# A change to a kernel

A Trainium2 kernel in raw Bass. Each change is traced through the code before it is run; then its result is given, and at the end why.

## The inputs

From the reference program:

~~~python
kernel_name = 'mk_gps_d1_gnn_r8_977a46'
~~~

The reference program's inputs, by name, type and shape:

~~~text
x: float32 [6250, 256]
src: int32 [206250]
dst: int32 [206250]
L0_gnn_W: float32 [4, 256, 64]
L0_gnn_att_src: float32 [4, 64]
L0_gnn_att_dst: float32 [4, 64]
L0_gnn_bias: float32 [256]
L0_mix_t: float32 [4]
L0_mix_w_qkv: float32 [256, 384]
L0_mix_mem_kv: float32 [2, 4, 32, 4]
L0_mix_w_out: float32 [128, 256]
L0_mix_b_out: float32 [256]
L0_mix_g_out: float32 [256]
L0_mix_g_pre: float32 [256]
L0_ffn_gamma: float32 [256]
L0_ffn_beta: float32 [256]
L0_ffn_Wr: float32 [256, 8]
L0_ffn_br: float32 [8]
L0_ffn_W1: float32 [8, 256, 512]
L0_ffn_b1: float32 [8, 512]
L0_ffn_W2: float32 [8, 512, 256]
L0_ffn_b2: float32 [8, 256]
~~~

## The kernel

This version passes the check below. Parts that the changes do not touch are left out, as marked.

~~~python
from contextlib import ExitStack
import concourse.bass as bass
from concourse import mybir
ALU = mybir.AluOpType
ACT = mybir.ActivationFunctionType
AX = mybir.AxisListType
F32 = mybir.dt.float32
I32 = mybir.dt.int32
P = 128
N_NODES = 6250
DIM = 256
TILES = -(-N_NODES // P)
N_PAD = TILES * P
# ... lines 14 to 22 left out
SUB = 4
BLOCK = SUB * P
BLOCKS = -(-N_EDGES // BLOCK)
WIN = 32
ACC_C = N_PAD // WIN + 1
# ... lines 28 to 54 left out
class Own:
    def __init__(self, eng, sem):
        self.eng, self.sem, self.base, self.k = eng, sem, 0, 0
    def step(self, ins):
        ins.then_inc(self.sem, 1)
        self.k += 1
        return ins
    def wait(self):
        self.eng.wait_ge(self.sem, self.base + self.k)
    def do(self, ins):
        self.step(ins)
        self.wait()
def bcast(ap, axis, n):
    v = ap.unsqueeze(axis)
    shape = list(v.shape)
    shape[axis] = n
    return v.to_broadcast(shape)
def at(n, size=1):
    return bass.ds(n * size, size)
def gps_layer(nc, x, xT, src, dst, firsts, g_W, g_asrc, g_adst, g_bias, w_qkv, mem_kv, w_out, b_out, g_out, g_pre,
# ... lines 75 to 80 left out
    run_rows = nc.dram_tensor("run_rows", [GT * SLOT, MROW], F32)
    ctx = ExitStack()
    with ctx:
        def sb(name, shape, dt=F32, stack=ctx):
            return stack.enter_context(nc.sbuf_tensor(name, shape, dt))
        acc = sb("acc", [P, ACC_C * HC + TILES * DIM])
        region = sb("region", [P, REGION])
# ... lines 88 to 92 left out
        before = sb("before", [P, P])
# ... lines 94 to 111 left out
        dve_steps = Own(None, ctx.enter_context(nc.semaphore("dve_steps")))
        with ExitStack() as mix_ctx:
            src_idx = sb("src_idx", [P, (BLOCKS + 2) * SUB], I32, mix_ctx)[:, :]
            dst_raw = sb("dst_raw", [P, BLOCKS * SUB], I32, mix_ctx)[:, :]
            drep = sb("drep", [P, ACC_C * 8], stack=mix_ctx)[:, :].rearrange("p (c f) -> p c f", f=8)
            bm = sb("bm", [P, SUB * 8], stack=mix_ctx)[:, :].rearrange("p (j c) -> p j c", j=SUB)
# ... lines 118 to 128 left out
    own.do(dve.scalar_tensor_tensor(out=tmp[:, :], in0=tmp[:, :], scalar=0.25, in1=tmp[:, :], op0=ALU.mult, op1=ALU.mult))
def join_variances(dve, own, st, mv, tmp):
    own.do(dve.tensor_tensor(mv[:, :, 1], st[:, :, 2], st[:, :, 5], ALU.add))
    own.do(dve.scalar_tensor_tensor(out=mv[:, :, 1], in0=mv[:, :, 1], scalar=1.0 / DIM, in1=tmp[:, :],
                                    op0=ALU.mult, op1=ALU.add))
# ... lines 134 to 142 left out
def row_semaphores(nc, ctx, tag):
    return {n: ctx.enter_context(nc.semaphore(f"{tag}_{n}")) for n in ROW_SEMS}
# ... lines 145 to 160 left out
def rows_part(g, sems, ps):
    acc, ident, ones, valid, w_self = (g[k] for k in ("acc", "ident", "ones", "valid", "w_self"))
    table, base_rows, out, expert_in = (g[k] for k in ("table", "base_rows", "out", "expert_in"))
    before, token, rank, mask_et, wr, brow, affine, eps2, taken = (g[k] for k in (
        "before", "token", "rank", "mask_et", "wr", "brow", "affine", "eps2", "taken"))
    ticks, slots, mask_te, spot, cap, run_rows = (g[k] for k in ("ticks", "slots", "mask_te", "spot", "cap", "run_rows"))
    acc3 = acc[:, 0:ACC_C * HC].rearrange("p (c f) -> p c f", f=HC)
    AW = G_HEADS * HC
    E = EXPERTS
    rows_at = [ACC_C * HC]
    def carve(size, dt=F32):
        v = acc[:, rows_at[0]:rows_at[0] + size]
        rows_at[0] += size
        assert rows_at[0] <= ACC_C * HC + ROWS_SIZE, rows_at[0] - ACC_C * HC
        return v if dt == F32 else v.bitcast(dt)
# ... lines 176 to 240 left out
    def send_runs(sp, r, q):
# ... lines 242 to 248 left out
        for e in range(2 * part_of, 2 * part_of + 2):
            v = sp.value_load(run_at[0:1, j * E + e:j * E + e + 1], min_val=0, max_val=N_PAD * 512 + 511)
            to = expert_in[e * CAP:(e + 1) * CAP, :][bass.ds(v >> 9, P), :]
            sp.dma_start(to.rearrange("(a b) c -> a (b c)", a=16),
                         run_rows[j * SLOT:(j + 1) * SLOT, :][bass.ds(v & 511, P), :].rearrange("(a b) c -> a (b c)", a=16)).then_inc(landed.sem, 16)
# ... lines 254 to 257 left out
    def scatter(pool, r, j):
        rows = P if r.first + j < TILES - 1 else LAST
        for c in range(2):
            pool.indirect_dma_start(
                out=expert_in[:, :], out_offset=bass.IndirectOffsetOnAxis(ap=place[0:rows, c, j:j + 1], axis=0),
# ... lines 263 to 283 left out
    def scalar(act, r, u):
        n = r.gt
        if u in TILE_STEPS if r.spread else u == 4:
# ... lines 287 to 290 left out
            for j in [TILE_STEPS.index(u)] if r.spread else range(n):
                for h in range(G_HEADS):
                    w = (r.first + j) * G_HEADS + h
                    m = act.activation(h_all[:, j, h * HC:(h + 1) * HC], h_all[:, j, h * HC:(h + 1) * HC], ACT.Identity,
                                       scale=w_self[:, w:w + 1])
            if u in (4, TILE_STEPS[-1]):
                m.then_inc(dev_ready, 1)
        elif u in (5.3, 5.6, 6) and (r.spread or u == 6):
            if u == 5.3 or not r.spread:
                act.wait_ge(var_ready, 2 * r.k + 1)
            for j in range(n)[slice(*THIRDS[(5.3, 5.6, 6).index(u)])] if r.spread else range(n):
                for h in range(G_HEADS):
                    m = act.activation(h_all[:, j, h * HC:h * HC + F_HEAD], h_all[:, j, h * HC:h * HC + F_HEAD], ACT.Identity,
                                       scale=rl_all[:, j, h:h + 1])
            if u == 6:
                m.then_inc(dev_ready, 1)
        elif u == 10:
            act.wait_ge(var_ready, 2 * r.k + 2)
            act.activation(sdev_all[:, 0:n], mv_all[:, 0:n, 1], ACT.Sqrt, bias=eps2[:, 0:1], scale=1.0 + LN_EPS).then_inc(dev_ready, 1)
        for j in range(n)[2 * (u - 12):2 * (u - 11)] if u >= 12 else ():
# ... lines 311 to 313 left out
            act.activation(sent_rows[:, j, 0:DIM], x_all[:, j, :], ACT.Identity,
                           bias=shift_all[:, j:j + 1], scale=scale_all[:, j:j + 1]).then_inc(n_ready, 1)
        for j in pair(u, 14, r):
            act.wait_ge(n_ps, pair_end(j, r))
            for c in range(KC):
                m = act.activation(xT[:, j % 2, c * P:(c + 1) * P], ps[3][:, j % 2 * DIM + c * P:j % 2 * DIM + (c + 1) * P],
                                   ACT.Identity, bias=affine[:, 1, c:c + 1], scale=affine[:, 0, c:c + 1])
# ... lines 321 to 325 left out
        if j is not None:
# ... lines 327 to 331 left out
            act.activation(sorted_rows[m % 4][:, c, :], ps[3][:, 0:MROW], ACT.Copy).then_inc(turned_out.sem, 1)
# ... lines 333 to 368 left out
    def pick(dve, own, n, values, k, onehot):
        work, gate = work_all[:, 0:n], gate_all[:, 0:n]
        own.do(dve.tensor_reduce(top[:, k, 0:n], values, AX.X, ALU.max))
        own.do(dve.tensor_tensor(work, values, bcast(top[:, k, 0:n], 2, E), ALU.is_equal))
        own.do(dve.tensor_tensor(work, work, bcast(rank[:, :], 1, n), ALU.mult))
        own.do(dve.tensor_reduce(gate, work, AX.X, ALU.max))
        own.do(dve.tensor_tensor(onehot, bcast(rank[:, :], 1, n), bcast(gate, 2, E), ALU.is_equal))
    def vector(dve, own, r, u):
# ... lines 377 to 381 left out
        scale, shift, sdev, t1, gate = (v[:, 0:n] for v in (scale_all, shift_all, sdev_all, t1_all, gate_all))
        num, base = heads(h_in, HC), heads(x1, F_HEAD)
        if u == 5:
            if r.alone:
                dve.wait_ge(row_in, rows_in_by(r))
                weight = w_self[:, r.first * G_HEADS:(r.first + n) * G_HEADS].rearrange("p (t h) -> p t h", h=G_HEADS)
                own.do(dve.tensor_tensor(num, num, bcast(weight, 3, HC), ALU.mult))
# ... lines 389 to 395 left out
        elif u == 7:
            if r.alone:
                own.do(dve.tensor_tensor(num[:, :, :, 0:F_HEAD], num[:, :, :, 0:F_HEAD], bcast(rl, 3, F_HEAD), ALU.mult))
# ... lines 399 to 402 left out
        elif u == 8:
            for j in range(n):
                own.step(dve.bn_stats(st[:, j, :], x1[:, j, :]))
# ... lines 406 to 409 left out
        elif u == 11:
            dve.wait_ge(dev_ready, 1 if r.alone else 3 * r.k + 3)
            own.do(dve.reciprocal(scale, sdev))
            own.do(dve.scalar_tensor_tensor(out=shift, in0=mv[:, :, 0], scalar=-1.0, in1=scale, op0=ALU.mult, op1=ALU.mult))
            dve.sem_inc(scale_ready, 1)
        elif pair(u, 16, r):
            for j in pair(u, 16, r):
                dve.wait_ge(l_ps, pair_end(j, r))
                m = dve.tensor_tensor(lg[:, j, :], ps[3][:, j % 2 * E:(j % 2 + 1) * E], brow[:, :], ALU.add)
                own.step(m)
# ... lines 420 to 424 left out
        elif u == 30:
# ... lines 426 to 428 left out
            own.do(dve.tensor_tensor(both, both, bcast(valid[:, tile_range], 2, E), ALU.mult))
# ... lines 430 to 432 left out
        elif u == 32:
# ... lines 434 to 440 left out
            own.do(dve.tensor_tensor(pos, pos, bcast(taken[:, :], 1, n), ALU.add))
            if r.turned:
# ... lines 443 to 448 left out
                own.do(dve.tensor_tensor(spot3[0:1], pos[0:1], bcast(cap[0:1, :], 1, n), ALU.subtract))
# ... lines 450 to 493 left out
    def wait(self, eng, n):
        eng.wait_ge(self.sem, self.base + n)
def tile_list(dve, own, g, count, tiles, partial, parts=(0, 1)):
# ... lines 497 to 505 left out
    own.do(dve.tensor_tensor(l3, bcast(upto[:, :], 1, count), bcast(ramp[:, 0:count], 2, E), ALU.is_le))
    own.do(dve.tensor_reduce(sums[:, 0:count], l3, AX.X, ALU.add))
    own.do(dve.tensor_scalar(e_out, sums[:, 0:count], float(E - 1), None, ALU.min))
    own.do(dve.tensor_tensor(l3, l3, bcast(coef[:, :], 1, count), ALU.mult))
    own.do(dve.tensor_reduce(sums[:, 0:count], l3, AX.X, ALU.add))
    own.do(dve.scalar_tensor_tensor(out=sums[:, 0:count], in0=ramp[:, 0:count], scalar=float(MT), in1=sums[:, 0:count],
                                    op0=ALU.mult, op1=ALU.add))
    own.do(dve.scalar_tensor_tensor(out=s_out, in0=done[:, 0:1].to_broadcast([1, count]), scalar=float(MT), in1=sums[:, 0:count],
                                    op0=ALU.mult, op1=ALU.add))
# ... lines 515 to 528 left out
    own.do(dve.scalar_tensor_tensor(out=coef[:, 0:E - 1], in0=done[:, 1:E], scalar=float(MT), in1=coef[:, 0:E - 1],
                                    op0=ALU.mult, op1=ALU.add))
    own.do(dve.scalar_tensor_tensor(out=coef[:, :], in0=done[:, :], scalar=float(-MT), in1=coef[:, :], op0=ALU.mult, op1=ALU.add))
# ... lines 532 to 537 left out
def place_tables(dve, own, g, ps, noted_ps):
# ... lines 539 to 542 left out
    first_slot = bcast(g["cap"][:, :], 2, LISTED)
    own.step(dve.memset(offset, float(ZERO_ROW)))
    own.step(dve.tensor_copy(b3[:, :, 0], g["cap"][:, :]))
    own.do(dve.tensor_copy(noted, ps[:, 0:2 * LISTED * EXPERTS]))
    own.step(dve.scalar_tensor_tensor(out=b3[:, :, 1:], in0=d, scalar=float(MT), in1=first_slot, op0=ALU.mult, op1=ALU.add))
    own.do(dve.tensor_tensor(o3[:, :, 0:LISTED], u, d, ALU.subtract))
    own.do(dve.scalar_tensor_tensor(out=o3[:, :, 0:LISTED], in0=o3[:, :, 0:LISTED], scalar=float(MT), in1=first_slot,
                                    op0=ALU.mult, op1=ALU.subtract))
    own.step(dve.tensor_copy(change[:, 0:1], offset[:, 0:1]))
    own.do(dve.tensor_tensor(change[:, 1:], offset[:, 1:], offset[:, 0:PLACE_STEPS - 1], ALU.subtract))
def place_rows(dve, own, g, i):
    bound, change, passed, inside, y_at = (g["place_buffers"][k] for k in ("bound", "change", "passed", "inside", "y_at"))
    def per_step(v):
        return bcast(bcast(v, 1, GT), 1, 2)
    tile_range = slice(i * GT, (i + 1) * GT)
    s = g["slots"][:, :, tile_range]
    own.do(dve.tensor_tensor(passed, bcast(s, 3, PLACE_STEPS), per_step(bound), ALU.is_ge))
# ... lines 560 to 569 left out
def weigh_rows(dve, own, gates, choice, expert):
    own.wait()
    own.do(dve.scalar_tensor_tensor(out=gates, in0=choice[:, :, 0], scalar=expert, in1=choice[:, :, 2], op0=ALU.is_equal, op1=ALU.mult))
    own.step(dve.tensor_tensor(gates, gates, choice[:, :, 1], ALU.add))
def carried_part(g, sems, added, ps):
# ... lines 575 to 582 left out
    def first_tiles(sp, times):
# ... lines 584 to 587 left out
        for n in range(2):
            v = sp.value_load(g["tile_start"][0:1, n:n + 1], min_val=0, max_val=EXPERTS * CAP + (EXPERTS - 1) * MT)
            xeT_ready.wait(sp, CARRIED - 1 + n)
            sp.dma_start(xe[:, n], expert_in[bass.ds(v, MT), :].rearrange("(b p) d -> p b d", p=P)).then_inc(xe_in[n].sem, 16)
            if n == 0:
                e = sp.value_load(g["tile_expert"][0:1, 0:1], min_val=0, max_val=EXPERTS - 1)
                ye_ready.wait(sp, CARRIED - 1)
                w1, w2 = ws[0][:, 0:KC * FF].rearrange("p (c f) -> p c f", f=FF), ws[0][:, KC * FF:].rearrange("p (c d) -> p c d", d=DIM)
                sp.dma_start(w1, g["W1"][bass.ds(e, 1)].rearrange("o (c p) f -> p (o c) f", p=P)).then_inc(w_in[0].sem, 16)
                sp.dma_start(w2, g["W2"][bass.ds(e, 1)].rearrange("o (c p) d -> p (o c) d", p=P)).then_inc(w_in[0].sem, 16)
# ... lines 598 to 603 left out
    def sync(sp, m, tiles):
# ... lines 605 to 608 left out
        v = sp.value_load(carry_s[0:1, q, m % CARRY:m % CARRY + 1], min_val=0, max_val=EXPERTS * CAP + (EXPERTS - 1) * MT)
# ... lines 610 to 612 left out
        sp.dma_start(xe[:, s], expert_in[bass.ds(v, MT), :].rearrange("(b p) d -> p b d", p=P)).then_inc(xe_in[s].sem, 16)
        e = sp.value_load(carry_e[0:1, q, m % CARRY:m % CARRY + 1], min_val=0, max_val=EXPERTS - 1)
        w1, w2 = ws[s][:, 0:KC * FF].rearrange("p (c f) -> p c f", f=FF), ws[s][:, KC * FF:].rearrange("p (c d) -> p c d", d=DIM)
        sp.dma_start(w1, g["W1"][bass.ds(e, 1)].rearrange("o (c p) f -> p (o c) f", p=P)).then_inc(w_in[s].sem, 16)
        sp.dma_start(w2, g["W2"][bass.ds(e, 1)].rearrange("o (c p) d -> p (o c) d", p=P)).then_inc(w_in[s].sem, 16)
        sp.dma_start(b2s[s], g["b2"][bass.ds(e, 1), :].rearrange("o d -> (o d)").partition_broadcast(P)).then_inc(w_in[s].sem, 16)
# ... lines 619 to 668 left out
    def vector(dve, own, m, v):
        q, s = m // CARRY, m % 2
        if v == 1:
            e = dve.value_load(carry_e[0:1, q, m % CARRY:m % CARRY + 1], min_val=0, max_val=EXPERTS - 1)
# ... lines 673 to 675 left out
            own.step(dve.tensor_copy(b1s[:, m % 4, :], b1T[:, at(e, FC + 1)]))
            own.step(dve.tensor_copy(choice[:, m % 4], xe[:, s, :, DIM + 1:]))
# ... lines 678 to 682 left out
        elif v == 8:
# ... lines 684 to 687 left out
            own.do(dve.tensor_tensor(y, ps[2][:, :].rearrange("p (b d) -> p b d", b=2), bcast(b2s[s], 1, 2), ALU.add))
            dve.tensor_tensor(y, y, bcast(gates[:, m % 4, :], 2, DIM), ALU.mult).then_inc(ye_ready.sem, 1)
    carried.vector = vector
    return carried
def main_stage(nc, g):
    acc, region, ident, ones, valid, spans, w_self, drep, bm, mask_te, spot, run_rows = (g[k] for k in (
        "acc", "region", "ident", "ones", "valid", "spans", "w_self", "drep", "bm", "mask_te", "spot", "run_rows"))
    table, base_rows, qkv_rows, expert_in = (g[k] for k in ("table", "base_rows", "qkv_rows", "expert_in"))
    before, token_i, token, rank_i, rank, cap_i, cap, taken, mask_et, wr, brow, affine, eps2 = (g[k] for k in (
        "before", "token_i", "token", "rank_i", "rank", "cap_i", "cap", "taken", "mask_et", "wr", "brow", "affine", "eps2"))
# ... lines 698 to 700 left out
    acc3 = acc[:, 0:ACC_C * HC].rearrange("p (c f) -> p c f", f=HC)
    LATE = ACC_C * HC
    x_all = acc[:, LATE:LATE + TILES * DIM].rearrange("p (t d) -> p t d", d=DIM)
    TAIL = 120 * HC
    SL, ML = 4, 4
# ... lines 706 to 731 left out
            for q in range(4 * GT):
                RUN_STEPS[s + TURN_AT + 5 + q] = (k, q)
    QUICK = STARTS[-1] + 33
    for d, us in ((0, (0,)), (2, (4, 5)), (3, (6, 7)), (4, (8, 9)), (5, (10,)), (6, (11,)), (7, (12, 13)), (8, (14, 15)),
                  (9, (16, 17)), (10, (18, 19)), (11, (20,)), (12, (29,)), (13, (30,)), (14, (31,)), (15, (32,)), (16, (33,)),
                  (17, (35,))):
        STEPS.setdefault(QUICK + d, []).extend((EARLY - 1, u) for u in us)
    STARTS.append(QUICK)
    assert QUICK + 17 < BLOCKS and all(b - a > 33 for a, b in zip(STARTS[:-2], STARTS[1:]))
    SENDS = {}
    for j in range(SIZES[EARLY - 2]):
        SENDS.setdefault(QUICK + 5 + j // 2, []).append((EARLY - 2, j))
    assert max(SENDS) < BLOCKS + 4
    used = [0]
    def carve(*shape, dt=F32):
        size = 1
        for s in shape:
            size *= s
        v = region[:, used[0]:used[0] + size]
        used[0] += size
        assert used[0] <= REGION - 2 * 2 * MROW, used[0]
        if dt != F32:
            v = v.bitcast(dt)
        if len(shape) > 1:
            names = "abcd"[:len(shape)]
            v = v.rearrange(f"p ({' '.join(names)}) -> p {' '.join(names)}", **{k: n for k, n in zip(names, shape)})
# ... lines 758 to 765 stand in the diff
    lg = carve(2, SUB, G_HEADS)
    ex = carve(2, SUB, G_HEADS)
    z = carve(SUB, 2 * G_HEADS)
    idx = carve(SL * SUB, dt=I32)
    here = carve(2, BLOCKS)
    bases = carve(BLOCKS, dt=I32)
    column = carve(BLOCKS + 1, dt=I32)
    offset = carve(BLOCKS, dt=I32)
    bases_f = carve(2, BLOCKS)
    win_i = carve(WIN, dt=I32)
    win = carve(WIN)
    part_i = carve(1, dt=I32)
    own_row = carve(1)
    badn = carve(4)
    spans_f = carve(1)
    xr = carve(XR, DIM)
    att, tmp = xr[:, 0:2], xr[:, 2]
    xT_tiles = carve(XT, KC, P)
    w_q = carve(KC, 3 * HID)
    qkv = carve(2, KV_W + HID)
    tail = [TAIL]
    def in_tail(size):
        v = acc[:, tail[0]:tail[0] + size]
        tail[0] += size
        assert tail[0] <= LATE
        return v
    small = in_tail(8 * TILES * G_HEADS).rearrange("p (a b) -> p a b", a=8)
# ... lines 793 to 859 left out
    with ExitStack() as ctx:
        def sem(name):
            return ctx.enter_context(nc.semaphore(name))
        def sb(name, shape, dt=F32):
            return ctx.enter_context(nc.sbuf_tensor(name, shape, dt))
        def pb(name):
            return ctx.enter_context(nc.psum_tensor(name, [P, 512], F32))
        ps_s, ps_p, ps_x = [pb(f"ps_s{i}") for i in range(2)], [pb(f"ps_p{i}") for i in range(2)], [pb(f"ps_x{i}") for i in range(4)]
# ... lines 868 to 892 left out
        (idx_ready, mask_ready, maskT_ps, maskT_ready, dlog_ps, logits_ready, ex_ready, w_ready, block_ps,
         block_done, span_ready, span_ps) = (sem(n) for n in (
             "idx_ready", "mask_ready", "maskT_ps", "maskT_ready", "dlog_ps", "logits_ready", "ex_ready",
             "w_ready", "block_ps", "block_done", "span_ready", "span_ps"))
        sems = dict(idx_ready=idx_ready, mask_ready=mask_ready, maskT_ps=maskT_ps, maskT_ready=maskT_ready, dlog_ps=dlog_ps,
# ... lines 898 to 940 left out
        def step(n, first):
            k = n - first
            return k // 2 if 0 <= k < 2 * X_GROUPS and k % 2 == 0 else None
# ... lines 944 to 954 left out
        def _(sp):
# ... lines 956 to 1029 left out
            for n in range(FREE_FROM, BLOCKS):
# ... lines 1031 to 1045 left out
                if n == NOTES_AT + 16:
                    blank_ready.wait(sp, 1)
                    spare = expert_in[EXPERTS * CAP:, :].rearrange("(t s p) d -> p s t d", s=2, p=P)
                    for i in range(2):
                        sp.dma_start(spare[:, i], bcast(blank[:, i, :], 1, EXPERTS)).then_inc(blank_out.sem, 16)
# ... lines 1051 to 1058 left out
        def _(pool):
# ... lines 1060 to 1067 left out
            pool.memset(bm, 1.0).then_inc(own_p, 1)
            pool.wait_ge(own_p, 3)
            pool.affine_select(out=bm, in_=bm, compare_op=ALU.is_ge, fill=0.0, base=0,
                               pattern=[[-WIN, SUB], [0, 8]], channel_multiplier=1).then_inc(own_p, 1)
            pool.wait_ge(own_p, 4)
            pool.affine_select(out=bm, in_=bm, compare_op=ALU.is_ge, fill=0.0, base=WIN - 1,
# ... lines 1074 to 1078 left out
            pool.memset(drep[:, ACC_C - 1, :], 0.0).then_inc(consts, 1)
# ... lines 1080 to 1104 left out
            def body(n, s):
                if not isinstance(n, int) or n >= SL:
                    pool.wait_ge(block_ps, n - (SL - 1))
                for j in range(SUB):
                    pool.indirect_dma_start(
                        out=rows[:, s, j, :], out_offset=None, in_=table[:, :],
                        in_offset=bass.IndirectOffsetOnAxis(ap=src_idx[:, n * SUB + j:n * SUB + j + 1], axis=0),
# ... lines 1112 to 1124 left out
        def _(act):
# ... lines 1126 to 1128 left out
            def deviation(i):
# ... lines 1130 to 1132 left out
                act.activation(s2[:, r], mv[:, r, 1], ACT.Sqrt, scale=float(DIM)).then_inc(sqrts, 1)
            def table_rows(n):
                i, j = n // XG, n % XG
                act.wait_ge(h_ps, n + 1)
                if i >= 2 and j == 0:
                    act.wait_ge(table_out[i % 2], 16 * XG * (i // 2))
                    act.wait_ge(sd_ready, i - 1)
                act.activation(hrow[:, i % 2, j, 0:G_HEADS * HC].rearrange("p (h f) -> p h f", f=HC)[:, :, 0:F_HEAD],
                               ps_x[n % 4][:, 0:DIM].rearrange("p (h f) -> p h f", f=F_HEAD), ACT.Copy,
                               scale=rstd[:, n:n + 1])
                act.activation(hrow[:, i % 2, j, G_HEADS * HC:], ps_x[n % 4][:, DIM:DIM + 12], ACT.Copy,
                               scale=rstd[:, n:n + 1]).then_inc(h_ready, 1)
            deviation(0)
            for n in range(TILES):
                if n % XG == XG - 2 and n // XG + 1 < X_GROUPS:
                    deviation(n // XG + 1)
                if n % XG == 0:
                    act.wait_ge(scales, n // XG + 1)
                table_rows(n)
            act.memzero(xT_group[:, (X_GROUPS - 1) % XN].rearrange("p c n -> p (c n)")).then_inc(zeroed, 1)
            for c4 in range(SUB):
                act.wait_ge(drow_ps, c4 + 1)
                act.activation(drep[:, c4:ACC_C - 1:SUB, :], ps_x[c4][:, 0:TILES * 8].rearrange("p (t c) -> p t c", c=8),
                               ACT.Copy).then_inc(drep_ready, 1)
            act.wait_ge(dlog, 1)
            act.activation(w_self[:, :], small[:, 0, :], ACT.Exp).then_inc(self_done, 1)
            act.wait_ge(self_done, 1)
            act.wait_ge(here_ready, 1)
# ... lines 1161 to 1169 stand in the diff
                    r = slice(h * WIN, (h + 1) * WIN)
                    m = act.activation(ps_p[s % 2][r, 0:HC], ps_p[s % 2][r, HC:2 * HC], ACT.Copy)
                m.then_inc(heads_ready, 1)
            def body(n, s, ahead=2):
                act.wait_ge(logits_ready, n + 1)
                act.activation(ex_ps(s), lg[:, s % 2], ACT.Exp).then_inc(ex_ready, 1)
                if n >= 1:
                    own_heads(n - 1, s + SL - 1)
                if ahead == 2 or n + 2 < BLOCKS:
                    mask_copy(n + 2, s + 2)
            def projections(n):
                a = n - A0
                if 0 <= a < TILES:
                    act.wait_ge(scales, X_GROUPS + 1)
                    if a >= XR:
                        act.wait_ge(a_base, a - XR + 1)
                    act.activation(xr[:, a % XR, :], x_all[:, a, :], ACT.Identity,
                                   bias=r_bias[:, a:a + 1], scale=un_scale[:, a:a + 1]).then_inc(a_xr, 1)
                a = n - A0 - 2
                if 0 <= a < TILES:
                    act.wait_ge(a_qkv_ps, a + 1)
                    if a >= 2:
                        act.wait_ge(qkv_out[a % 2], 16 * (a // 2))
                        k_seen.wait(act, a - 1)
                    act.activation(qkv[:, a % 2, 0:3 * HID], ps_x[2 + a % 2][:, 0:3 * HID], ACT.Copy,
                                   scale=r_scale[:, a:a + 1]).then_inc(a_qkv, 1)
            def keys(n):
                b = step(n, B0 + 1)
# ... lines 1198 to 1202 left out
            def mixing(n):
# ... lines 1204 to 1208 left out
                if ij:
# ... lines 1210 to 1213 left out
                    act.activation(qT[:, m % 2, :], ps_x[m % 2][:, 0:P], ACT.Copy).then_inc(qT_ready, 1)
                ij = tile_at(n, C0 + 7)
                if ij:
# ... lines 1217 to 1220 left out
                    act.activation(mixed[:, i % 2, j, :], ps_x[3][:, 0:DIM], ACT.Copy).then_inc(o_copied, 1)
# ... lines 1222 to 1243 left out
        def _(pe):
# ... lines 1245 to 1249 left out
            pe.wait_ge(weights, 1)
            column_sums(ps_p[0][:, 0:DIM + 12], w_h)
            pe.wait_ge(weights, 2)
            for n in range(TILES):
                i, j = n // XG, n % XG
                if j == 0:
                    pe.wait_ge(xT_in[i % XN], 16 * (i // XN + 1))
                if n >= 4:
                    pe.wait_ge(h_ready, n - 3)
                for c in range(KC):
                    m = pe.matmul(ps_x[n % 4][:, 0:DIM + 12], xT_group[:, i % XN, c, j * P:(j + 1) * P], w_h[:, c, :],
                                  start=c == 0, stop=c == KC - 1)
                m.then_inc(h_ps, 1)
            pe.wait_ge(smax_ready, 1)
            pe.transpose(ps_p[0][0:G_HEADS, 0:P], small[:, 7, 0:G_HEADS], ident[:, :]).then_inc(smax_T, 1)
            pe.wait_ge(bases_f_ready, 1)
            pe.matmul(ps_s[0][:, 0:BLOCKS], ones[0:1, :], bases_f[0:1, 1, :], start=True, stop=True).then_inc(bases_ps, 1)
            pe.wait_ge(gdiag, 1)
            pe.matmul(ps_p[1][:, 0:G_HEADS], ones[0:G_HEADS, :], tmp[0:G_HEADS, 128:128 + G_HEADS],
                      start=True, stop=True).then_inc(gmax_ps, 1)
            pe.wait_ge(drow_ready, 1)
            for c4 in range(SUB):
                pe.matmul(ps_x[c4][:, 0:TILES * 8], spread[:, c4 * P:(c4 + 1) * P], drow,
                          start=True, stop=True).then_inc(drow_ps, 1)
            def turn(n, s):
                pe.wait_ge(mask_ready, n + 1)
# ... lines 1276 to 1285 stand in the diff
                if ahead == 2 or n + 2 < BLOCKS:
                    pe.wait_ge(logits_ready, n + 1)
                    turn(n + 2, s + 2)
                pe.wait_ge(w_ready, n + 1)
                if n >= 2:
                    pe.wait_ge(block_done, n - 1)
                for j in range(SUB):
                    for i in range(2):
                        m = pe.matmul(ps_p[s % 2][i * 2 * WIN:(i + 1) * 2 * WIN, 0:SUMS_W],
                                      wts[:, s % 2, j, 2 * i:2 * i + 2].rearrange("p h w -> p (h w)"),
                                      rows[:, s, j, i * SUMS_W:(i + 1) * SUMS_W], start=j == 0, stop=j == SUB - 1)
                m.then_inc(block_ps, 1)
            def projections(n):
                if n == A0 - 2:
                    pe.wait_ge(wq_ready, 1)
                    column_sums(ps_x[0][:, 0:3 * HID], w_q)
                a = n - A0 - 1
                if 0 <= a < TILES:
                    pe.wait_ge(xT_in[a % XT], 16 * (XT_BEFORE[a % XT] + a // XT + 1))
                    if a >= 2:
                        pe.wait_ge(a_qkv, a - 1)
                    else:
                        pe.wait_ge(wq_ready, 2)
                    for c in range(KC):
                        m = pe.matmul(ps_x[2 + a % 2][:, 0:3 * HID], xT_tiles[:, a % XT, c, :], w_q[:, c, :],
                                      start=c == 0, stop=c == KC - 1)
                    m.then_inc(a_qkv_ps, 1)
            def keys(n):
# ... lines 1314 to 1322 left out
                b = step(n, B0 + 2)
# ... lines 1324 to 1388 left out
        def _(dve):
# ... lines 1390 to 1409 left out
            def centre(w, sums):
                for c in range(KC):
                    own.step(dve.scalar_tensor_tensor(out=w[:, c, :], in0=sums, scalar=-1.0 / DIM, in1=w[:, c, :],
                                                      op0=ALU.mult, op1=ALU.add))
                own.wait()
            def columns_of_blocks():
                own.do(dve.tensor_scalar(column[0:1, 0:BLOCKS], bases[0:1, :], 5, None, ALU.arith_shift_right))
                own.do(dve.tensor_scalar(offset[0:1, :], bases[0:1, :], WIN - 1, None, ALU.bitwise_and))
                own.step(dve.tensor_copy(bases_f[0:1, 0, :], bases[0:1, :]))
# ... lines 1419 to 1425 left out
            def tile_stats(n):
                if n % XG == 0:
                    dve.wait_ge(x_in[n // XG], 16)
                own.step(dve.bn_stats(st[:, n, :], x_all[:, n, :]))
# ... lines 1430 to 1449 left out
            def node_logit(i):
                dve.wait_ge(h_ready, (i + 1) * XG)
                own.step(dve.tensor_copy(sd3[:, i * XG:(i + 1) * XG, 0:4], hrow[:, i % 2, :, G_HEADS * HC:G_HEADS * HC + 4]))
# ... lines 1453 to 1466 left out
            own.do(dve.tensor_tensor(sm(1), s_, bcast(valid[:, :], 2, G_HEADS), ALU.mult))
            own.do(dve.tensor_scalar(s1[:, :], valid[:, :], 1e30, -1e30, ALU.mult, ALU.add))
            own.do(dve.tensor_tensor(sm(1), sm(1), bcast(s1[:, :], 2, G_HEADS), ALU.add))
# ... lines 1470 to 1474 left out
            own.step(dve.tensor_copy(spread.rearrange("p (c j w) -> p c j w", c=SUB, j=SUB),
                                     bcast(ident[:, :].rearrange("p (c w) -> p c w", w=WIN), 2, SUB)))
# ... lines 1477 to 1479 left out
                                     kcol[0:G_HEADS, 0:1], None, ALU.mult))
            dve.sem_inc(gdiag, 1)
            own.step(dve.tensor_copy(win, win_i))
            own.do(dve.tensor_scalar(part_i, part_i, WIN - 1, None, ALU.bitwise_and))
            own.do(dve.tensor_copy(own_row, part_i))
            dve.wait_ge(gmax_ps, 1)
            own.do(dve.tensor_copy(small[:, 7, 0:G_HEADS], ps_p[1][:, 0:G_HEADS]))
            own.do(dve.tensor_tensor(sm(1), d_, bcast(small[:, 7, 0:G_HEADS], 1, TILES), ALU.add))
            own.do(dve.scalar_tensor_tensor(out=sm(2), in0=sm(1), scalar=SLOPE, in1=sm(1), op0=ALU.mult, op1=ALU.max))
            own.do(dve.scalar_tensor_tensor(out=sm(5), in0=sm(4), scalar=GUARD, in1=sm(2), op0=ALU.add, op1=ALU.min))
            own.step(dve.tensor_tensor(dr[:, :, 0:4], d_, sm(5), ALU.subtract))
            own.do(dve.scalar_tensor_tensor(out=dr[:, :, 4:8], in0=d_, scalar=SLOPE, in1=sm(5), op0=ALU.mult, op1=ALU.subtract))
            dve.sem_inc(drow_ready, 1)
            own.do(dve.tensor_tensor(sm(0), sm(4), sm(5), ALU.subtract))
            dve.sem_inc(dlog, 1)
            r0 = rel[:, 0:BLOCKS * SUB]
            dve.wait_ge(dst_in, 16)
            own.do(dve.tensor_scalar(dst_f.bitcast(I32), dst_raw[:, 0:BLOCKS * SUB], WIN - 1, None, ALU.bitwise_and))
            own.do(dve.tensor_copy(r0, dst_f.bitcast(I32)))
            own.do(dve.tensor_copy(dst_f, dst_raw[:, 0:BLOCKS * SUB]))
            own.do(dve.scalar_tensor_tensor(out=r0, in0=dst_f, scalar=-float(N_NODES), in1=r0, op0=ALU.add, op1=ALU.max))
            dve.wait_ge(bases_ps, 1)
            own.do(dve.tensor_scalar(here[:, 0, :], ps_s[0][:, 0:BLOCKS], own_row[:, 0:1], None, ALU.is_le))
            own.do(dve.tensor_scalar(here[:, 1, :], here[:, 0, :], -1.0, 1.0, ALU.mult, ALU.add))
            dve.sem_inc(here_ready, 1)
            dve.wait_ge(drep_ready, SUB)
# ... lines 1506 to 1515 stand in the diff
                dve.wait_ge(dlog_ps, n + 1)
                d8 = ps_s[s % 2][:, 2 * P:2 * P + SUB * 8].rearrange("p (j c) -> p j c", c=8)
                own.do(dve.tensor_tensor(z, rows[:, s, :, G_HEADS * HC:ROW], d8, ALU.add))
                dve.tensor_tensor(lg[:, s % 2], z[:, :, 0:4], z[:, :, 4:8], ALU.max).then_inc(logits_ready, 1)
            def weigh(n, s):
                dve.wait_ge(ex_ready, n + 1)
                if not isinstance(n, int) or n >= 2:
                    dve.wait_ge(block_ps, n - 1)
                dve.tensor_tensor(wts[:, s % 2], bcast(mask[:, n % ML], 2, G_HEADS), bcast(ex_ps(s), 3, WIN), ALU.mult).then_inc(w_ready, 1)
            def accumulate(n, s):
                c = dve.value_load(column[0:1, at(n)], min_val=0, max_val=ACC_C - 2)
                dve.wait_ge(heads_ready, n + 1)
                dve.wait_ge(block_done, n)
                for k in range(2):
                    a = acc3[:, bass.ds(c + k, 1), :].squeeze(1)
                    m = dve.scalar_tensor_tensor(out=a, in0=ps_p[s % 2][:, 0:HC], scalar=here[:, k, at(n)], in1=a,
                                                 op0=ALU.mult, op1=ALU.add)
                    if k == 0:
                        own.step(m)
                m.then_inc(block_done, 1)
            def body(n, s, ahead=3):
                more = ahead == 3 or n + 3 < BLOCKS
                logits(n, s)
                if more:
                    prepare(n + 3)
                weigh(n, s)
# ... lines 1542 to 1591 left out
            def keys(n):
# ... lines 1593 to 1602 left out
                b = step(n, B0)
                if b is not None:
                    dve.wait_ge(kv_loaded[b % 2], 16 * (b // 2 + 1))
                    k = kv_in[:, b % 2, :, 0:HID]
                    dve.tensor_tensor(k, k, bcast(kmb[:, :], 1, XG), ALU.subtract).then_inc(k_shift, 1)
                elif n == B0 + 16:
                    dve.wait_ge(ctx_ps, 1)
                    own.do(dve.reciprocal(kcol[:, 1:2], ps_x[2][:, HID:HID + 1]))
                    for h in range(M_HEADS):
                        r = slice(h * D_HEAD, (h + 1) * D_HEAD)
                        own.step(dve.tensor_scalar(cmat[r, r], ps_x[2][r, r], kcol[r, 1:2], None, ALU.mult))
# ... lines 1614 to 1626 left out
            def rows_constants(n):
                if n == 1:
                    dve.wait_ge(consts, 16)
                    own.step(dve.tensor_copy(token[:, :], token_i[:, :]))
                    own.step(dve.tensor_copy(rank[:, :], rank_i[:, :]))
                    own.step(dve.tensor_copy(cap[:, :], cap_i[:, :]))
                    own.step(dve.tensor_copy(taken[:, :], cap_i[:, :]))
                    own.step(dve.tensor_copy(ramp[:, :], ramp_i[:, :]))
                    own.step(dve.memset(unit[:, :], 1.0))
                    own.step(dve.memset(done[:, :], 0.0))
                    own.step(dve.tensor_copy(spot[:, :], spot[:, :].bitcast(I32)))
                elif n == 2:
                    own.step(dve.memset(eps2[:, :], LN_EPS * LN_EPS))
# ... lines 1640 to 1643 left out
            def order_check(n):
# ... lines 1645 to 1655 left out
                elif k == 2:
                    dve.wait_ge(bases_ps, 2)
                    own.do(dve.tensor_tensor(d3, d3, bcast(ps_x[3][:, b], 2, SUB), ALU.subtract))
# ... lines 1659 to 1664 left out
            def early_check(n):
                if n == B0 + 14:
                    own.do(dve.memset(first_of[0:1, :], 0.0))
                    for i in range(EARLY):
                        upto = STARTS[i + 1] if i + 1 < EARLY else BLOCKS
                        own.step(dve.memset(first_of[0:1, STARTS[i]:upto], float(sum(SIZES[:i + 1]) * P)))
# ... lines 1671 to 1681 left out
            def mixing(n):
# ... lines 1683 to 1687 left out
                if i is not None:
                    own.do(dve.tensor_tensor(q4(i), q4(i), bcast(q_sum[:, :], 2, D_HEAD), ALU.subtract))
# ... lines 1690 to 1696 left out
                if i is not None:
                    own.do(dve.scalar_tensor_tensor(out=q4(i), in0=q4(i), scalar=D_HEAD ** -0.5, in1=bcast(q_sum[:, :], 2, D_HEAD),
# ... lines 1699 to 1761 left out
def any_order_stage(nc, g):
    e = g["edge_buffers"]
    acc, ident, spans, drep, bm, taken, cap, done = (g[k] for k in ("acc", "ident", "spans", "drep", "bm", "taken", "cap", "done"))
    table = g["table"]
    acc3, src_idx, idx, dst_raw, rel, rows, mask, maskT, dsel, wts, lg, ex, z, win = (e[k] for k in (
        "acc3", "src_idx", "idx", "dst_raw", "rel", "rows", "mask", "maskT", "dsel", "wts", "lg", "ex", "z", "win"))
    with ExitStack() as ctx:
        ps_p = ctx.enter_context(nc.psum_tensor("ps_ap", [P, 512], F32))
        ps_s = ctx.enter_context(nc.psum_tensor("ps_as", [P, 512], F32))
        (indexed, masked, mask_ps, mask_back, dlog_ps, lg_ready, ex_ready, w_ready, sum_ps) = (e["sems"][n] for n in (
            "idx_ready", "mask_ready", "maskT_ps", "maskT_ready", "dlog_ps", "logits_ready", "ex_ready", "w_ready", "block_ps"))
# ... lines 1773 to 1776 left out
        ps_x = [ctx.enter_context(nc.psum_tensor(f"ps_ax{i}", [P, 512], F32)) for i in range(4)]
# ... lines 1778 to 1787 left out
        def steps(eng, once, body, rest):
            outside = eng.value_load(spans[0:1, 0:1], min_val=0, max_val=N_EDGES)
# ... lines 1790 to 1797 left out
        def _(sp):
            outside = sp.value_load(spans[0:1, 0:1], min_val=0, max_val=N_EDGES)
# ... lines 1800 to 1818 left out
                        carried.store(sp, m - 1)
                carried.store(sp, CARRIED - 1)
                carried.first_tiles(sp, 2)
                round_of(EARLY - 1)
                for i in range(2):
                    stored[i].wait(sp, 16 * (CARRIED // 2))
                carried.first_landed(sp)
        @block.gpsimd
        def _(pool):
            def once(n):
                pool.wait_ge(indexed, n + 1)
                pool.sem_inc(ticks, 1)
                for j in range(SUB):
                    pool.indirect_dma_start(
                        out=rows[:, 0, j, :], out_offset=None, in_=table[:, :],
                        in_offset=bass.IndirectOffsetOnAxis(ap=idx[:, j:j + 1], axis=0)).then_inc(gathered, 16)
            def rest():
                for k in range(TURNED, EARLY - 1):
                    for j in range(SIZES[k]):
                        part.send(pool, early_round(k, 1), j)
                pool.wait_ge(part.sent, 32 * 2 * MAIN_SENT)
            steps(pool, once, None, rest)
        @block.scalar
        def _(act):
            def once(n):
                act.wait_ge(summed, n * WINDOWS + (BLOCKS + 1))
# ... lines 1845 to 1851 stand in the diff
                def round_of(k):
                    for u in ROW_STEPS:
                        part.scalar(act, early_round(k, 1), u)
                for k in range(EARLY - 1):
                    round_of(k)
                for m in range(CARRIED):
                    for v in range(9):
                        carried.scalar(act, m, v)
                round_of(EARLY - 1)
            steps(act, once, body, rest)
        @block.tensor
        def _(pe):
            def body(m, n, v):
# ... lines 1865 to 1871 stand in the diff
                    for h in range(G_HEADS):
                        mm = pe.matmul(ps_p[h * WIN:(h + 1) * WIN, 0:HC], wts[:, 0, j, h, :],
                                       rows[:, 0, j, h * HC:(h + 1) * HC], start=j == 0, stop=j == SUB - 1)
                mm.then_inc(sum_ps, 1)
            def rest():
                def round_of(k):
                    for u in ROW_STEPS:
                        part.tensor(pe, early_round(k, 1), u)
                for k in range(EARLY - 1):
                    round_of(k)
                for m in range(CARRIED):
                    for v in range(9):
                        carried.tensor(pe, m, v)
                sems["listed"].wait(pe, LISTED + 1)
                send_notes(g, pe, ps_x[3], noted_ps)
                sems["listed"].wait(pe, LISTED + 2)
                round_of(EARLY - 1)
            steps(pe, lambda n: None, body, rest)
        @block.vector
        def _(dve):
            own = Own(dve, own_v)
            OWN = 3
            outside = dve.value_load(spans[0:1, 0:1], min_val=0, max_val=N_EDGES)
            with dve.If(outside > 0):
                own.do(dve.tensor_copy(rel[:, 0:BLOCKS * SUB], dst_raw[:, 0:BLOCKS * SUB]))
                own.do(dve.tensor_scalar(win, win, float((WINDOWS - 1) * WIN), None, ALU.add))
                own.do(dve.memset(acc[:, 0:ACC_C * HC], 0.0))
                dve.sem_inc(summed, 1)
                start = own.k
                with dve.Fori(0, BLOCKS) as n:
                    own.base, own.k = start + n * (WINDOWS * OWN + 1), 0
                    own.do(dve.tensor_scalar(win, win, float(-WINDOWS * WIN), None, ALU.add))
                    dve.sem_inc(ticks, 1)
                    inner = start + n * (WINDOWS * OWN + 1) + 1
                    with dve.Fori(0, WINDOWS) as v:
# ... lines 1907 to 1913 stand in the diff
                        dve.wait_ge(dlog_ps, m + (BLOCKS + 1))
                        d8 = ps_s[:, 2 * P:2 * P + SUB * 8].rearrange("p (j c) -> p j c", c=8)
                        own.do(dve.tensor_tensor(z, rows[:, 0, :, G_HEADS * HC:ROW], d8, ALU.add))
                        dve.tensor_tensor(lg[:, 0], z[:, :, 0:4], z[:, :, 4:8], ALU.max).then_inc(lg_ready, 1)
                        dve.wait_ge(ex_ready, m + (BLOCKS + 1))
                        dve.tensor_tensor(wts[:, 0], bcast(mask[:, 0], 2, G_HEADS), bcast(ex[:, 0], 3, WIN),
                                          ALU.mult).then_inc(w_ready, 1)
                        dve.wait_ge(sum_ps, m + (BLOCKS + 1))
                        a = acc3[:, at(v), :].squeeze(1)
                        dve.tensor_tensor(a, a, ps_p[:, 0:HC], ALU.add).then_inc(summed, 1)
                        assert own.k == OWN, own.k
                dve.wait_ge(summed, WINDOWS * BLOCKS + (BLOCKS + 1))
                own.base, own.k = start + BLOCKS * (WINDOWS * OWN + 1), 0
                own.do(dve.memset(done[:, :], 0.0))
                dve.tensor_copy(taken[:, :], cap[:, :]).then_inc(any_done, 1)
                dve.wait_ge(any_done, 1)
                def round_of(k):
                    for u in ROW_STEPS:
                        part.vector(dve, own, early_round(k, 1), u)
                for k in range(EARLY - 1):
                    round_of(k)
                for m in range(CARRIED):
                    if m % CARRY == 0:
                        q = m // CARRY
                        tile_list(dve, own, g, LISTS[q], list_at(g, q), False)
                        note_list(dve, own, g, q)
                        dve.sem_inc(sems["listed"].sem, 1)
# ... lines 1941 to 1952 left out
def tail_stage(nc, g):
    acc, region, ident, affine, taken = (g[k] for k in ("acc", "region", "ident", "affine", "taken"))
# ... lines 1955 to 1982 left out
    def carve(n):
        used[0] += n
        assert used[0] <= g["place_buffers"]["weights_at"]
        return region[:, used[0] - n:used[0]]
    with ExitStack() as ctx:
        def sb(name, shape, dt=F32):
            return ctx.enter_context(nc.sbuf_tensor(name, shape, dt))
        def sem(name):
            return ctx.enter_context(nc.semaphore(name))
        def pb(name):
            return ctx.enter_context(nc.psum_tensor(name, [P, 512], F32))
# ... lines 1994 to 2008 left out
        def after_rows(n, dt=F32):
            v = acc[:, spare[0]:spare[0] + n]
            spare[0] += n
            assert spare[0] <= ACC_C * HC + TILES * DIM
# ... lines 2013 to 2041 left out
        def pads(eng, half):
            for e in range(half * EXPERTS // 2, (half + 1) * EXPERTS // 2):
                v = eng.value_load(pad_at[0:1, e:e + 1], min_val=0, max_val=EXPERTS * CAP - MT)
                eng.dma_start(expert_in[bass.ds(v, MT), :].rearrange("(s p) d -> p s d", p=P),
                              pad_rows[:, :, :]).then_inc(pads_out, 16)
        @block.sync
        def _(sp):
            def rows_in(n):
                s = n % XS
                v = sp.value_load(tile_start[0:1, n:n + 1], min_val=0, max_val=EXPERTS * CAP + (EXPERTS - 1) * MT)
# ... lines 2052 to 2054 left out
                sp.dma_start(xe[s], expert_in[bass.ds(v, MT), :].rearrange("(b p) d -> p b d", p=P)).then_inc(xe_in[s], 16)
            def weights(n):
                s = n % WS
                e = sp.value_load(tile_expert[0:1, n:n + 1], min_val=0, max_val=EXPERTS - 1)
                if n >= WS:
                    sp.wait_ge(down_ps, n + 1 - WS)
                sp.dma_start(w1s[s], g["W1"][bass.ds(e, 1)].rearrange("o (c p) f -> p (o c) f", p=P)).then_inc(w_in[s].sem, 16)
                sp.dma_start(w2s[s], g["W2"][bass.ds(e, 1)].rearrange("o (c p) d -> p (o c) d", p=P)).then_inc(w_in[s].sem, 16)
# ... lines 2063 to 2093 left out
        def _(pool):
# ... lines 2095 to 2098 left out
            def early_rows(t):
                if t >= GS:
                    early_done.wait(pool, t - GS + 1)
                for c in range(2 - GATHERS_IN[t], 2):
                    pool.indirect_dma_start(
                        out=second[t % GS] if c else early[:, t, :], out_offset=None, in_=y_rows[:, :],
                        in_offset=bass.IndirectOffsetOnAxis(ap=y_at[:, c, t:t + 1], axis=0)).then_inc(y_in[t % GS].sem, 16)
            def result(n):
# ... lines 2107 to 2110 left out
                for b in range(2):
                    pool.indirect_dma_start(
                        out=out[:, :], out_offset=bass.IndirectOffsetOnAxis(ap=rows_of[:, n % MS, b:b + 1], axis=0),
# ... lines 2114 to 2195 left out
        def _(dve):
# ... lines 2197 to 2201 left out
            def rows_back(n):
                e = dve.value_load(tile_expert[0:1, n:n + 1], min_val=0, max_val=EXPERTS - 1)
# ... lines 2204 to 2207 left out
                own.step(dve.tensor_copy(b1s[:, n % MS, :], b1T[:, at(e, FC + 1)]))
                own.step(dve.tensor_copy(choice[:, n % MS], xe[n % XS][:, :, DIM + 1:]))
# ... lines 2210 to 2215 left out
            def result(n):
                e = dve.value_load(tile_expert[0:1, n:n + 1], min_val=0, max_val=EXPERTS - 1)
# ... lines 2218 to 2222 left out
                own.do(dve.tensor_tensor(y[:, n % 2], ps_y[n % 2][:, :].rearrange("p (b d) -> p b d", b=2),
                                         bcast(b2_sb[:, at(e, DIM)], 1, 2), ALU.add))
                dve.tensor_tensor(ye[n % YS], y[:, n % 2], bcast(gates[:, n % MS, :], 2, DIM), ALU.mult).then_inc(ye_ready, 1)
# ... lines 2226 to 2289 left out
~~~

## The check

Each version is built for the chip and then run in the instruction-level simulator with its race detector on. The run must end, and the outputs must be finite and agree with the reference within bounds. A version can fail by a data race, a semaphore race, a deadlock, NaN or inf, wrong values, a read of memory that it has not written, or a refusal by the build. The simulator fills memory that was never written with NaN and refuses most reads of bytes that still belong to an earlier tile.

## Change 1, to the kernel above

~~~diff
--- before.py
+++ after.py
@@ -758,8 +758,9 @@
         return v
     rows = carve(SL, SUB, ROW)
     mask = carve(ML, SUB, WIN)
-    maskT = carve(2, 2, P)
-    dsel = carve(ML, 2, SUB, 8)
+    maskT = carve(2, P)
+    dsel = carve(ML, SUB, 8)
+    t8 = carve(2, 8)
     wts = carve(2, SUB * G_HEADS, WIN).rearrange("p s (j h) w -> p s j h w", h=G_HEADS)
     over_rows = used[0]
     rel = carve((BLOCKS + 1) * SUB)
@@ -1161,9 +1162,7 @@
             act.memzero(acc[:, TAIL:LATE]).then_inc(zeroed, 1)
             def mask_copy(n, s):
                 act.wait_ge(maskT_ps, n + 1)
-                for k in range(2):
-                    m = act.activation(maskT[:, s % 2, k, :], ps_s[s % 2][:, 0:P], ACT.Copy, scale=here[:, k, at(n)])
-                m.then_inc(maskT_ready, 1)
+                act.activation(maskT[:, s % 2, :], ps_s[s % 2][:, 0:P], ACT.Copy).then_inc(maskT_ready, 1)
             def own_heads(n, s):
                 act.wait_ge(block_ps, n + 1)
                 for h in (1, 3):
@@ -1276,10 +1275,8 @@
                 pe.transpose(ps_s[s % 2][:, 0:P], mask[:, n % ML].rearrange("p j w -> p (j w)"), ident[:, :]).then_inc(maskT_ps, 1)
             def node_logits(n, s):
                 pe.wait_ge(maskT_ready, n + 1)
-                for k in range(2):
-                    m = pe.matmul(ps_s[s % 2][:, 2 * P:2 * P + SUB * 8], maskT[:, s % 2, k, :],
-                                  dsel[:, n % ML, k].rearrange("p j c -> p (j c)"), start=k == 0, stop=k == 1)
-                m.then_inc(dlog_ps, 1)
+                pe.matmul(ps_s[s % 2][:, 2 * P:2 * P + SUB * 8], maskT[:, s % 2, :],
+                          dsel[:, n % ML].rearrange("p j c -> p (j c)"), start=True, stop=True).then_inc(dlog_ps, 1)
             def body(n, s, ahead=2):
                 if ahead == 2 or n + 1 < BLOCKS:
                     node_logits(n + 1, s + 1)
@@ -1506,10 +1503,14 @@
             for i in range(2):
                 dve.wait_ge(table_out[i], 16 * XG * ((X_GROUPS + 1 - i) // 2))
             def prepare(n):
+                c = dve.value_load(column[0:1, at(n)], min_val=0, max_val=ACC_C - 2)
+                own.step(dve.tensor_scalar(t8[:, 0, :], drep[:, bass.ds(c, 1), :].squeeze(1), here[:, 0, at(n)], None, ALU.mult))
                 own.step(dve.tensor_tensor(mask[:, n % ML], bcast(rel[:, bass.ds(n * SUB, SUB)], 2, WIN), bcast(win, 1, SUB),
                                            ALU.is_equal))
-                c = dve.value_load(column[0:1, at(n)], min_val=0, max_val=ACC_C - 2)
-                own.do(dve.tensor_tensor(dsel[:, n % ML], bcast(bm, 1, 2), bcast(drep[:, bass.ds(c, 2), :], 2, SUB), ALU.mult))
+                own.wait()
+                own.do(dve.scalar_tensor_tensor(out=t8[:, 1, :], in0=drep[:, bass.ds(c + 1, 1), :].squeeze(1),
+                                                scalar=here[:, 1, at(n)], in1=t8[:, 0, :], op0=ALU.mult, op1=ALU.add))
+                own.do(dve.tensor_tensor(dsel[:, n % ML], bm, bcast(t8[:, 1, :], 1, SUB), ALU.mult))
                 dve.sem_inc(mask_ready, 1)
             def logits(n, s):
                 dve.wait_ge(gathered[s], slot_count(n, s, 64, SL))
@@ -1845,7 +1846,7 @@
                 act.activation(idx[:, 0:SUB], src_idx[:, at(n, SUB)], ACT.Copy).then_inc(indexed, 1)
             def body(m, n, v):
                 act.wait_ge(mask_ps, m + (BLOCKS + 1))
-                act.activation(maskT[:, 0, 0, :], ps_s[:, 0:P], ACT.Copy).then_inc(mask_back, 1)
+                act.activation(maskT[:, 0, :], ps_s[:, 0:P], ACT.Copy).then_inc(mask_back, 1)
                 act.wait_ge(lg_ready, m + (BLOCKS + 1))
                 act.activation(ex[:, 0], lg[:, 0], ACT.Exp).then_inc(ex_ready, 1)
             def rest():
@@ -1865,7 +1866,7 @@
                 pe.wait_ge(masked, m + (BLOCKS + 1))
                 pe.transpose(ps_s[:, 0:P], mask[:, 0].rearrange("p j w -> p (j w)"), ident[:, :]).then_inc(mask_ps, 1)
                 pe.wait_ge(mask_back, m + (BLOCKS + 1))
-                pe.matmul(ps_s[:, 2 * P:2 * P + SUB * 8], maskT[:, 0, 0, :], dsel[:, 0, 0].rearrange("p j c -> p (j c)"),
+                pe.matmul(ps_s[:, 2 * P:2 * P + SUB * 8], maskT[:, 0, :], dsel[:, 0].rearrange("p j c -> p (j c)"),
                           start=True, stop=True).then_inc(dlog_ps, 1)
                 pe.wait_ge(w_ready, m + (BLOCKS + 1))
                 for j in range(SUB):
@@ -1907,7 +1908,7 @@
                         m = n * WINDOWS + v
                         own.base, own.k = inner + v * OWN, 0
                         own.do(dve.tensor_scalar(win, win, float(WIN), None, ALU.add))
-                        own.do(dve.tensor_tensor(dsel[:, 0, 0], bm, bcast(drep[:, at(v), :].squeeze(1), 1, SUB), ALU.mult))
+                        own.do(dve.tensor_tensor(dsel[:, 0], bm, bcast(drep[:, at(v), :].squeeze(1), 1, SUB), ALU.mult))
                         dve.tensor_tensor(mask[:, 0], bcast(rel[:, bass.ds(n * SUB, SUB)], 2, WIN), bcast(win, 1, SUB),
                                           ALU.is_equal).then_inc(masked, 1)
                         dve.wait_ge(gathered, n * 64 + (GATHERED + 64))
~~~

### Trace

1. The diff, hunk by hunk.
 - Carve: `maskT` goes from (2, 2, P) to (2, P), `dsel` from (ML, 2, SUB, 8) to (ML, SUB, 8); new `t8` (2, 8), all in `region`.
 - `mask_copy` (ScalarE): two scaled copies become one unscaled copy into `maskT[:, s % 2, :]`; `here` leaves this engine's loop.
 - `node_logits` (TensorE): two accumulating matmuls become one, start and stop both True.
 - `prepare` (VectorE): `value_load` moves up; `t8[:, 0]`, the mask, `t8[:, 1]` and `dsel` are computed, with `here` as pointer scalar.
 - Four lines in the any-order stage (ScalarE, TensorE, VectorE) drop one index of `maskT` or `dsel`.

2. Algebra of the main path. Before, the logit of edge e was the sum over k of (sum over partitions p of maskT[p,e] * here[p,k] * bm[p,j,c] * drep[p,c+k,f]). The factor here[p,k] depends only on p and the block, so it can move from the maskT row to the dsel row. After: t8[p,1,f] = drep[p,c,f]*here0 + drep[p,c+1,f]*here1, and dsel = bm*t8. here0 is a 0/1 value from `ALU.is_le` and here1 is 1 - here0, so each t8 entry is one drep value exactly or that value plus zero. The partition axis must agree: the transpose of `mask` [edge, (j w)] puts (j, w) on partitions, the same p that scaled the ScalarE copy per partition. The same p indexes dsel and `here`. The sum is equal.

3. Does 0 times drep give NaN? drep column ACC_C-1 is memset to 0.0 by `pool.memset(drep[:, ACC_C - 1, :], 0.0)`. The others are written by the copies `drep[:, c4:ACC_C - 1:SUB, :]` for c4 0..3. TILES = 49, N_PAD = 6272, ACC_C = 197; 0:196 by 4 gives 49 columns for each c4. All 197 columns are written. c is at most ACC_C - 2 = 195, c+1 at most 196, within range. The former code multiplied bm by the same values, so finite values are needed there also.

4. Shapes. `bm` is [p, SUB, 8] by its rearrange "p (j c) -> p j c". `bcast(t8[:, 1, :], 1, SUB)` unsqueezes at axis 1 to [P, 1, 8] and broadcasts to [P, 4, 8]. Output `dsel[:, n % ML]` is [P, 4, 8]. They match. `drep[:, bass.ds(c, 1), :].squeeze(1)` is [P, 8]; the accumulate code does the same on `acc3` with a register offset, and the any-order code does `drep[:, at(v), :].squeeze(1)`. `bass.ds(c + 1, 1)` uses an expression of the loaded value, as `bass.ds(c + k, 1)` in `accumulate`. The `t8[:, 0, :]` operands are [P, 8]. `here[:, 0, at(n)]` is [P, 1], the form already used as pointer scalar in `accumulate` on VectorE. The sizes hold.

5. Is `n % ML` an integer in `prepare`? It is unchanged, used on mask as before; `at(n)` is `bass.ds(n, 1)`, which `column[0:1, at(n)]` already uses with the same n. Legal alike for integer or register.

6. Order inside `prepare`, by the Own class. `own.step` increments; `own.wait` waits for all counts. First trip, n = 0: step(t8[0]) makes k+1; step(mask) makes k+2; `own.wait()` waits for both; the scalar_tensor_tensor reads t8[0] after that and is waited by `do`; the dsel multiply reads t8[1] after that and is waited by `do`. Then `sem_inc(mask_ready, 1)`. So mask and dsel are both complete before the increment. The Trainium skill states that on VectorE the DRAIN does not make a same-engine read after write safe; both read-after-write pairs have a semaphore wait.

7. Does the write of t8[0] at trip n+1 collide with its reader at trip n? The reader is the scalar_tensor_tensor, and a `do` waits on it and on the dsel op. Both are complete before the next prepare. No overlap; a single t8 buffer suffices.

8. The count of own increments. Per prepare, before: step + do = 2. After: step, step, do, do = 4. Does any code hold a constant for it, as OWN = 3 does in the any-order stage? Any base handling of the main loop would be in left-out lines. `main_stage` has `for n in range(FREE_FROM, BLOCKS)`, and `body(n, s)` uses tests such as `isinstance(n, int)`, so a register loop may exist with an own-base constant. In the any-order stage the base is `inner + v * OWN` with an assert on own.k. Whether the main stage has a similar constant, or derives it from own.k, is not printed. The printed lines carry no constant for it; the any-order count is unchanged: win, dsel and z, three `do`s.

9. Slot reuse of `dsel` and `mask`. prepare(n+3) runs after logits(n) in body. dsel slot (n+3) % 4 = (n-1) % 4 was read by node_logits(n-1), whose `dlog_ps` reached n before logits(n-1) passed. The wait `dve.wait_ge(dlog_ps, n + 1)` in logits(n) covers matmul n, later than n-1. mask slot n-1 is read by the weigh of n-1 on VectorE, and by the transpose, before dlog_ps of n-1. The new mask write is issued after logits(n)'s `own.do`, on the same engine. weigh(n-1) reads `mask[:, (n-1) % ML]` on VectorE before that `own.do`, and body(n-1) continues after it with `accumulate`. No change in this except the mask op's place after one more op.

10. Readers of `drep` and `here` by VectorE. drep is written by ScalarE and closed by `dve.wait_ge(drep_ready, SUB)`. Its last column is written by GpSimd with an increment on `consts`, and rows_constants' wait on `consts` (n == 1) is later. The old prepare read `bass.ds(c, 2)` of the same drep, so column c+1 was read under the same waits; column 196 still is read only when c = 195. `here` is written by VectorE with `own.do`, ahead of prepare. Closed.

11. ScalarE side: `mask_copy` writes maskT slot s % 2. Its former reader is the matmul two blocks back. mask_copy(n+2) comes after `logits_ready` n+1, which follows `dlog_ps` n+1, so matmul n is finished. The single copy increments maskT_ready once; before, the second increment-bearing copy did. node_logits waits n+1. The ScalarE wait `here_ready` stays, ahead of `act.memzero(acc[:, TAIL:LATE])`. The scale argument's removal leaves plain `Copy` of PSUM to SBUF.

12. PSUM: the matmul writes `ps_s[s % 2][:, 256:288]` with start True, the same bank as the transpose at 0:128. start was True on the first of the pair before; the flags now clear and overwrite in one. `stop` has no effect on trn2 by the Trainium skill's PSUM page. mask_copy(n) reads ps_s before maskT_ready, so the bank is not shared in time any more than before; the shorter ScalarE read also ends before the matmul by that semaphore.

13. Carve space: before 512 + 4*2*32 = 256 gives 768 words; after 256 + 128 + 16 = 400. The region use shrinks by 368 words. Do fixed offsets depend on it? `over_rows = used[0]` is taken after, shifted down by 368 words; its use is in left-out lines, as is `place_buffers`. The carve assert only bounds from above. Any overlay that counts from `over_rows` would move with it.

14. Edge stage names: `edge_buffers` hands over maskT, dsel, mask and so on; t8 is not used there. `maskT[:, 0, :]` is [P, P] and `dsel[:, 0]` is [P, 4, 8]; the rearrange "p j c -> p (j c)" fits. All three consumers are edited alike. Other users of maskT or dsel in left-out lines are not visible; the printed ones are all covered.

15. Quadrants and hazards: all VectorE operands start at partition 0. t8 in0 and in1 are both SBUF at the same quadrant, so the Trainium skill's hang clause for two inputs in different quadrants does not apply. `t8[:, 0]` as in1 with the pointer scalar of `here` is likewise partition 0.

16. Weighing: the riskiest new access is the read of t8[0] by the fused op; `own.wait()` closes it, and `own.do` closes t8[1]. The open points are the unseen own-count in the main loop and unseen overlays; no printed line contradicts the change. The forecast is a pass.

Verdict before the run: it passes the check (chance of passing: 83 in 100).

### Result

The version passed the check.

## Why change 1 passed

A near version failed with a data race:

~~~text
RaceCondition: Single-core race (core 0)
READ(region) without proper synchronization with prior op WRITE(region) which is DVE instruction #162, but this READ is only synchronized with DVE instructions through #161.
Prior Instruction I-27675 : DVE TensorScalarPtr out=[dt.float32@region_set+5184:[[15600, 128], [1, 8]]] in=[dt.float32@drep_set:R[DVE_tmp_27680][[1576, 128], [1, 8]], dt.float32@region_set+7952:[[15600, 128], [1, 1]]] op0=AluOpType.mult reverse0=False op1=AluOpType.bypass reverse1=False apply_transpose=False is_tensor_scalar_addr=False is_scalar_tensor_tensor=False is_tensor_tensor_scan=False negate_second_output=False  update:S[dve_steps]++1
[cut]
~~~

From that version to this one:

~~~diff
--- before.py
+++ after.py
@@ -1508,4 +1508,5 @@
                 own.step(dve.tensor_tensor(mask[:, n % ML], bcast(rel[:, bass.ds(n * SUB, SUB)], 2, WIN), bcast(win, 1, SUB),
                                            ALU.is_equal))
+                own.wait()
                 own.do(dve.scalar_tensor_tensor(out=t8[:, 1, :], in0=drep[:, bass.ds(c + 1, 1), :].squeeze(1),
                                                 scalar=here[:, 1, at(n)], in1=t8[:, 0, :], op0=ALU.mult, op1=ALU.add))
~~~

The easiest place to break is `prepare`. It now builds the dsel row in a chain: `t8[:, 0, :]` is written by one VectorE instruction, read as `in1` by the `scalar_tensor_tensor` that writes `t8[:, 1, :]`, and that is read by the dsel multiply. The first two instructions use `own.step`, which only increments. The line that orders them is `own.wait()`, placed after the mask instruction. It waits for both steps, the t8 write and the mask. The second link is closed by `own.do`, which waits itself.

The near version differs only by lacking that line. Its message names the pair: a WRITE(region) by a `TensorScalarPtr` with 8 elements out, `drep_set` and a one-column pointer scalar in, `op0=AluOpType.mult`, and `update:S[dve_steps]++1`. Among the printed lines that is the `t8[:, 0, :]` instruction. The READ was synchronized only through #161, while the write is #162. The reader is cut from the message, but `t8` is new in this change and the only line that reads `t8[:, 0, :]` is the `scalar_tensor_tensor`.

The rule comes from the message; the Trainium skill's VectorE page agrees that the engine's DRAIN does not make a same-engine read after write safe. Here a wait or an explicit drain is needed to pass the check.

The rest holds because `here` depends only on partition and block, so moving it from maskT to the dsel row leaves the sum equal.

The trace in hindsight. The forecast was right. Step 6 decided it: it counted the two steps before `own.wait()` and the `do` after it, and so covered both links of the t8 chain. One count is false: step 1 says four lines of the any-order stage drop an index, but the diff edits three lines there, with four operands. The forecast does not rest on it.

Steps 8, 9, 10 and 13 rested partly on left-out lines: the main loop's own count, now 4 per `prepare` instead of 2; the place of `accumulate` in `body`; the wait that covers the last drep column; and the users of `over_rows`. The pass settles these for the simulator run. It says nothing of the chip.

To carry over. When a change splits one VectorE instruction into a chain through a small scratch tile, check for each link that a semaphore wait or an explicit drain, not merely an increment, stands between the write and the read on that same engine.
